# A change to a kernel

A Trainium2 kernel in raw Bass. Each change is traced through the code before it is run; then its result is given, and at the end why.

## The kernel

This version passes the check below.

~~~python
from contextlib import ExitStack
import concourse.bass as bass
from concourse import mybir
ALU = mybir.AluOpType
ACT = mybir.ActivationFunctionType
AX = mybir.AxisListType
F32 = mybir.dt.float32
F32R = mybir.dt.float32r
P = 128
C = P // 2
WA = WB = 0
WQ, WK = WA, WA + C
NORM_W, NORM_B, BIAS_QK = P, P + 1, P + 2
VAL_T = P + 3
OUT_W = VAL_T + P
BIAS_O, BIAS_V = OUT_W + P, OUT_W + P + 1
LAYER_COLS = OUT_W + P + 2
EPS = (1e-5, 1e-6)
HEAD = 2
LAYERS = 2
RING = 3
CHUNKS = 4
QUARTER = P // 4
NEIGHBOUR = [lane ^ 1 for lane in range(32)]
def attention_pair(nc, x, layer_params, consts, out):
    B, _, HALF = x.shape
    N = 2 * HALF
    TILES = N // P
    UNITS = LAYERS * B
    LAST = UNITS - 1
    SCALE = float(C) ** -0.5
    JS = HALF // P
    POOL_ADDS = TILES - 2
    with ExitStack() as ctx:
        def sb(name, shape, dt=F32):
            return ctx.enter_context(nc.sbuf_tensor(name, shape, dt))
        def psum(name, shape):
            return ctx.enter_context(nc.psum_tensor(name, shape, F32))
        def sem(name):
            return ctx.enter_context(nc.semaphore(name))
        xs = sb("xs", [P, (LAYERS + 1) * B * HALF])
        layer = [sb(f"layer{n}", [P, LAYER_COLS]) for n in range(LAYERS)]
        wvo = [sb(f"wvo{n}", [P, P]) for n in range(LAYERS)]
        out_const = [sb(f"out_const{n}", [P, 1]) for n in range(LAYERS)]
        bias_q = [sb(f"bias_q{n}", [P, 1]) for n in range(LAYERS)]
        bias_k = [sb(f"bias_k{n}", [P, 1]) for n in range(LAYERS)]
        const_sb = sb("const_sb", [P, 2 * P])
        ident = const_sb[:, 0:P]
        ones = sb("ones", [P, C])
        ones_r = sb("ones_r", [P, P], F32R)
        minus_half = sb("minus_half", [P, 1])
        warm = sb("warm", [P, 1])
        stats = sb("stats", [P, 24])
        moments = sb("moments", [P, 2])
        neg_mean = sb("neg_mean", [P, 1])
        var_eps = sb("var_eps", [P, 1])
        rstd = sb("rstd", [P, 1])
        gain = sb("gain", [P, UNITS])
        shift = sb("shift", [P, UNITS])
        h = sb("h", [P, HALF])
        q_hi = [sb(f"q_hi{b}", [P, HALF], F32R) for b in range(RING)]
        q_lo = [sb(f"q_lo{b}", [P, HALF], F32R) for b in range(RING)]
        keys = [sb(f"keys{b}", [P, 2 * N], F32R) for b in range(RING)]
        full_q = sb("full_q", [P, HALF])
        full_k = sb("full_k", [P, HALF])
        q_row = [sb(f"q_row{b}", [P, HALF], F32R) for b in range(2)]
        vals = [sb(f"vals{b}", [P, HALF]) for b in range(RING)]
        part_max = [sb(f"part_max{b}", [P, 2 * TILES]) for b in range(2)]
        neg_max = sb("neg_max", [P, TILES])
        max_cols = sb("max_cols", [P, TILES * C])
        max_rows = sb("max_rows", [TILES, P], F32R)
        probs = [sb(f"probs{t}", [P, N]) for t in range(TILES)]
        prob_sum = [sb(f"prob_sum{b}", [P, N]) for b in range(2)]
        attn = [sb(f"attn{b}", [P, HALF]) for b in range(2)]
        quarter_rden = sb("quarter_rden", [P, HALF // 2])
        rden = sb("rden", [P, HALF])
        ps_scores = [psum(f"ps_scores{b}", [P, N]) for b in range(2)]
        ps_max = psum("ps_max", [P, N])
        ps_attn = psum("ps_attn", [P, HALF])
        ps_misc = psum("ps_misc", [P, HALF])
        x_in = [sem(f"x_in{b}") for b in range(B)]
        params_in = [sem(f"params_in{n}") for n in range(LAYERS)]
        consts_in = sem("consts_in")
        ones_set = sem("ones_set")
        half_set = sem("half_set")
        ones_r_set = sem("ones_r_set")
        wvo_zero = sem("wvo_zero")
        rows_zero = sem("rows_zero")
        cols_zero = sem("cols_zero")
        biases_set = sem("biases_set")
        setup_mm = sem("setup_mm")
        setup_done = sem("setup_done")
        stat_step = sem("stat_step")
        var_ready = sem("var_ready")
        rstd_ready = sem("rstd_ready")
        gain_ready = sem("gain_ready")
        affine_ready = sem("affine_ready")
        h_ready = sem("h_ready")
        proj_mm = sem("proj_mm")
        q_hi_done = sem("q_hi_done")
        k_hi_done = sem("k_hi_done")
        q_full = sem("q_full")
        k_full = sem("k_full")
        q_lo_done = sem("q_lo_done")
        k_lo_done = sem("k_lo_done")
        first_k_hi = sem("first_k_hi")
        head_q_lo = sem("head_q_lo")
        head_k_lo = sem("head_k_lo")
        v_mm = sem("v_mm")
        v_copied = sem("v_copied")
        x_biased = sem("x_biased")
        hi_swapped = [sem(f"hi_swapped{b}") for b in range(RING)]
        lo_swapped = [sem(f"lo_swapped{b}") for b in range(RING)]
        max_mm = sem("max_mm")
        max_done = sem("max_done")
        max_joined = sem("max_joined")
        max_turned = sem("max_turned")
        max_staged = sem("max_staged")
        row_in = [sem(f"row_in{b}") for b in range(2)]
        scores_mm = sem("scores_mm")
        exp_done = sem("exp_done")
        pv_mm = sem("pv_mm")
        first_added = sem("first_added")
        added = sem("added")
        late_added = sem("late_added")
        den_mm = sem("den_mm")
        attn_copied = sem("attn_copied")
        quarter_done = sem("quarter_done")
        rden_in = sem("rden_in")
        rden_done = sem("rden_done")
        normed = sem("normed")
        final_done = sem("final_done")
        stored = sem("stored")
        def slot(unit):
            return slice(unit * HALF, (unit + 1) * HALF)
        def chunk(c):
            return slice(c * HALF // CHUNKS, (c + 1) * HALF // CHUNKS)
        def halves():
            return (slice(0, HALF), slice(HALF, N))
        def ring_count(unit):
            return 32 * (unit // RING + 1)
        def last_row(unit):
            return 32 * (unit // 2) if unit % 2 == 0 else 32 * (unit // 2 + 1)
        def low_count(later, head, unit):
            return (head, unit + 1) if unit < HEAD else (later, unit + 1 - HEAD)
        def quarter(q):
            return slice(q * QUARTER, (q + 1) * QUARTER)
        HI, LO = slice(0, HALF), slice(HALF, N)
        HI_X, LO_X = slice(N, N + HALF), slice(N + HALF, 2 * N)
        LATE = prob_sum[(LAST + 1) % 2]
        EARLY = 4
        block = ctx.enter_context(nc.Block())
        @block.sync
        def _(sp):
            for b in range(B):
                sp.dma_start(xs[:, slot(b)], x[b]).then_inc(x_in[b], 16)
            def swap_hi(u):
                t = keys[u % RING]
                sp.wait_ge(k_hi_done if u else first_k_hi, u if u else 1)
                sp.dma_start(t[0:C, HI_X].bitcast(F32), t[C:P, HI].bitcast(F32)).then_inc(hi_swapped[u % RING], 16)
                sp.dma_start(t[C:P, HI_X].bitcast(F32), t[0:C, HI].bitcast(F32)).then_inc(hi_swapped[u % RING], 16)
            def swap_lo(u):
                t = keys[u % RING]
                sp.wait_ge(*low_count(k_lo_done, head_k_lo, u))
                sp.dma_start(t[0:C, LO_X].bitcast(F32), t[C:P, LO].bitcast(F32)).then_inc(lo_swapped[u % RING], 16)
                sp.dma_start(t[C:P, LO_X].bitcast(F32), t[0:C, LO].bitcast(F32)).then_inc(lo_swapped[u % RING], 16)
            def place_rows(u):
                sp.wait_ge(max_staged, u + 1)
                if u == 1:
                    sp.wait_ge(rows_zero, 1)
                for n in range(2):
                    row = q_row[u % 2][n * C:n * C + 1, :].bitcast(F32).rearrange("p (t n) -> p t n", t=JS)
                    sp.dma_start(row, max_rows[n * JS:(n + 1) * JS, :].bitcast(F32)).then_inc(row_in[u % 2], 16)
            def spread_rden(u):
                sp.wait_ge(quarter_done, 2 * u + 2)
                if u:
                    sp.wait_ge(normed, u)
                for q in (0, 2):
                    for block in (q, q + 1):
                        sp.dma_start(rden[quarter(block), 0:HALF // 2],
                                     quarter_rden[quarter(q), :]).then_inc(rden_in, 16)
            def store(image, parts):
                unit = UNITS - B + image
                for part in range(parts):
                    sp.wait_ge(final_done, unit + 1 + part)
                    cols = slice(part * HALF // parts, (part + 1) * HALF // parts)
                    at = (unit + B) * HALF
                    sp.dma_start(out[image, :, cols], xs[:, at + cols.start:at + cols.stop]).then_inc(stored, 16)
            for u in range(2):
                swap_hi(u)
                swap_lo(u)
            for w in range(UNITS):
                if w:
                    spread_rden(w - 1)
                if w + 2 < UNITS:
                    swap_hi(w + 2)
                    swap_lo(w + 2)
                if w + 1 < UNITS:
                    place_rows(w + 1)
                if w > B:
                    store(w - 1 - B, 1)
            store(B - 1, CHUNKS)
            sp.wait_ge(stored, 16 * (B - 1 + CHUNKS))
        @block.gpsimd
        def _(pool):
            pool.memset(ones[:, :], 1.0).then_inc(ones_set, 1)
            pool.memset(minus_half[:, :], -0.5).then_inc(half_set, 1)
            for n in range(LAYERS):
                pool.memset(wvo[n][:, :], 0.0).then_inc(wvo_zero, 1)
            pool.memset(max_cols[:, :], 0.0).then_inc(cols_zero, 1)
            pool.memset(ones_r[:, :].bitcast(F32), 1.0).then_inc(ones_r_set, 1)
            def root(u):
                pool.wait_ge(var_ready, u + 1)
                if u:
                    pool.wait_ge(gain_ready, u)
                pool.tensor_tensor(rstd[:, :], var_eps[:, :], minus_half[:, :], ALU.pow).then_inc(rstd_ready, 1)
            def low_parts(u):
                pool.wait_ge(q_hi_done, u + 1)
                pool.wait_ge(q_full, u + 1)
                pool.tensor_tensor(q_lo[u][:, :], full_q[:, :], q_hi[u][:, :].bitcast(F32),
                                   ALU.subtract).then_inc(head_q_lo, 1)
                if u:
                    pool.wait_ge(k_hi_done, u)
                else:
                    pool.wait_ge(first_k_hi, 1)
                pool.wait_ge(k_full, u + 1)
                pool.tensor_tensor(keys[u][:, LO], full_k[:, :], keys[u][:, HI].bitcast(F32),
                                   ALU.subtract).then_inc(head_k_lo, 1)
            def add(u, t):
                pool.wait_ge(exp_done, TILES * u + t + 1)
                if t == 2:
                    pool.wait_ge(first_added, u + 1)
                else:
                    pool.wait_ge(added, POOL_ADDS * u + t - 2)
                total = prob_sum[u % 2]
                pool.tensor_tensor(total[:, :], total[:, :], probs[t][:, :], ALU.add).then_inc(added, 1)
            def finish(u):
                a = attn[u % 2]
                pool.wait_ge(rden_in, 128 * (u + 1))
                pool.wait_ge(attn_copied, u + 1)
                pool.tensor_tensor(a[:, :], a[:, :], rden[:, :], ALU.mult).then_inc(normed, 1)
                pool.wait_ge(normed, u + 1)
                pool.wait_ge(x_biased, u + 1)
                pool.tensor_tensor(xs[:, slot(u + B)], a[:, :], xs[:, slot(u)], ALU.add).then_inc(final_done, 1)
            def finish_last(u):
                a = attn[u % 2]
                at = (u + B) * HALF
                pool.wait_ge(attn_copied, u + 1)
                for c in range(CHUNKS):
                    cols = chunk(c)
                    pool.wait_ge(rden_done, c + 1)
                    pool.tensor_tensor(a[:, cols], a[:, cols], rden[:, cols], ALU.mult).then_inc(normed, 1)
                    pool.wait_ge(normed, u + c + 1)
                    pool.tensor_tensor(xs[:, at + cols.start:at + cols.stop], a[:, cols],
                                       xs[:, u * HALF + cols.start:u * HALF + cols.stop],
                                       ALU.add).then_inc(final_done, 1)
            pool.wait_ge(half_set, 1)
            root(0)
            pool.memset(q_row[1][:, :].bitcast(F32), 0.0).then_inc(rows_zero, 1)
            root(1)
            low_parts(0)
            low_parts(1)
            root(2)
            for w in range(UNITS):
                for t in range(2, TILES if w < LAST else EARLY):
                    add(w, t)
                    if t == 4 and w:
                        finish(w - 1)
                    if t == 5 and B - 1 <= w + 3 < UNITS:
                        root(w + 3)
                if w == LAST:
                    finish(w - 1)
            pool.wait_ge(x_biased, UNITS)
            finish_last(LAST)
        @block.scalar
        def _(act):
            act.dma_start(layer[0][:, :], layer_params[0]).then_inc(params_in[0], 16)
            act.dma_start(layer[1][:, :], layer_params[1]).then_inc(params_in[1], 16)
            act.dma_start(const_sb[:, :], consts).then_inc(consts_in, 16)
            act.wait_ge(half_set, 1)
            act.activation(warm[:, :], minus_half[:, :], ACT.Exp)
            def spread_biases(n):
                act.wait_ge(params_in[n], 16)
                for rows in (slice(0, C), slice(C, P)):
                    act.activation(bias_q[n][rows, :], layer[n][0:C, BIAS_QK:BIAS_QK + 1], ACT.Copy)
                    mm = act.activation(bias_k[n][rows, :], layer[n][C:P, BIAS_QK:BIAS_QK + 1], ACT.Copy)
                mm.then_inc(biases_set, 1)
            def apply_norm(u):
                act.wait_ge(affine_ready, u + 1)
                if u:
                    act.wait_ge(v_mm, u)
                act.activation(h[:, :], xs[:, slot(u)], ACT.Identity, bias=shift[:, u:u + 1],
                               scale=gain[:, u:u + 1]).then_inc(h_ready, 1)
            def high_q(u):
                act.wait_ge(biases_set, u // B + 1)
                act.wait_ge(proj_mm, u + 1)
                act.activation(q_hi[u % RING][:, :], ps_scores[0][:, HI], ACT.Identity,
                               bias=bias_q[u // B][:, :]).then_inc(q_hi_done, 1)
            def high_k(u):
                act.activation(keys[u % RING][:, HI], ps_scores[0][:, LO], ACT.Identity,
                               bias=bias_k[u // B][:, :]).then_inc(k_hi_done, 1)
            def whole_q(u):
                if u:
                    act.wait_ge(head_q_lo, u)
                act.activation(full_q[:, :], ps_scores[0][:, HI], ACT.Identity,
                               bias=bias_q[u // B][:, :]).then_inc(q_full, 1)
            def whole_k(u):
                if u:
                    act.wait_ge(head_k_lo, u)
                else:
                    act.wait_ge(first_k_hi, 1)
                act.activation(full_k[:, :], ps_scores[0][:, LO], ACT.Identity,
                               bias=bias_k[u // B][:, :]).then_inc(k_full, 1)
            def copy_v(u):
                act.wait_ge(v_mm, u + 1)
                act.activation(vals[u % RING][:, :], ps_misc[:, :], ACT.Copy).then_inc(v_copied, 1)
            def bias_x(u):
                act.wait_ge(setup_done, u // B + 1)
                act.wait_ge(h_ready, u + 1)
                act.activation(xs[:, slot(u)], xs[:, slot(u)], ACT.Identity,
                               bias=out_const[u // B][:, :]).then_inc(x_biased, 1)
            def stage_first(u):
                act.wait_ge(max_turned, u + 1)
                act.activation(q_row[u % 2][:, :], ps_misc[:, :], ACT.Copy).then_inc(max_staged, 1)
            def stage_max(u):
                if u > 1:
                    act.wait_ge(row_in[(u - 1) % 2], last_row(u - 1))
                act.wait_ge(max_turned, u + 1)
                act.activation(max_rows[:, :], ps_misc[0:TILES, 0:P], ACT.Copy).then_inc(max_staged, 1)
            def exp(u, t):
                act.wait_ge(scores_mm, TILES * u + t + 1)
                if u:
                    act.wait_ge(pv_mm, TILES * (u - 1) + t + 1)
                    if t < 2:
                        act.wait_ge(first_added, u)
                    else:
                        act.wait_ge(added, POOL_ADDS * (u - 1) + t - 1)
                act.activation(probs[t][:, :], ps_scores[t % 2][:, :], ACT.Exp, scale=SCALE).then_inc(exp_done, 1)
            def copy_attn(u):
                act.wait_ge(pv_mm, TILES * (u + 1))
                if u >= 2:
                    act.wait_ge(final_done, u - 1)
                act.activation(attn[u % 2][:, :], ps_attn[:, :], ACT.Copy).then_inc(attn_copied, 1)
            def spread_rden(u):
                act.wait_ge(quarter_done, 2 * u + 2)
                if u:
                    act.wait_ge(normed, u)
                for q in (1, 3):
                    for block in (q - 1, q):
                        act.dma_start(rden[quarter(block), HALF // 2:HALF],
                                      quarter_rden[quarter(q), :]).then_inc(rden_in, 16)
            apply_norm(0)
            spread_biases(0)
            high_q(0)
            whole_q(0)
            whole_k(0)
            copy_v(0)
            apply_norm(1)
            bias_x(0)
            spread_biases(1)
            high_q(1)
            high_k(1)
            whole_q(1)
            whole_k(1)
            copy_v(1)
            bias_x(1)
            stage_first(0)
            for w in range(UNITS):
                prep = w + 2 < UNITS
                exp(w, 0)
                exp(w, 1)
                if prep:
                    apply_norm(w + 2)
                if w:
                    copy_attn(w - 1)
                exp(w, 2)
                exp(w, 3)
                if prep:
                    high_q(w + 2)
                    high_k(w + 2)
                    bias_x(w + 2)
                if w:
                    spread_rden(w - 1)
                if prep:
                    copy_v(w + 2)
                exp(w, 4)
                exp(w, 5)
                if w + 1 < UNITS:
                    stage_max(w + 1)
                exp(w, 6)
                exp(w, 7)
            copy_attn(LAST)
        @block.vector
        def _(dve):
            STEPS = 6
            def own_stats(u):
                if u >= B:
                    dve.wait_ge(final_done, u - B + 1)
                else:
                    dve.wait_ge(x_in[u], 16)
                dve.bn_stats(stats[:, 0:6], xs[:, slot(u)]).then_inc(stat_step, 1)
            def group_stats(u):
                base = STEPS * u
                dve.wait_ge(stat_step, base + 1)
                dve.stream_shuffle(stats[:, 6:12], stats[:, 0:6], NEIGHBOUR).then_inc(stat_step, 1)
                dve.wait_ge(stat_step, base + 2)
                dve.tensor_copy(stats[0:C, 12:24], stats[C:P, 0:12]).then_inc(stat_step, 1)
                dve.tensor_copy(stats[C:P, 12:24], stats[0:C, 0:12]).then_inc(stat_step, 1)
                dve.wait_ge(stat_step, base + 4)
                dve.bn_aggr(moments[:, :], stats[:, :]).then_inc(stat_step, 1)
                dve.wait_ge(stat_step, base + 5)
                if u:
                    dve.wait_ge(rstd_ready, u)
                dve.tensor_scalar(var_eps[:, :], moments[:, 1:2], EPS[u // B], None, ALU.add).then_inc(var_ready, 1)
                dve.tensor_scalar(neg_mean[:, :], moments[:, 0:1], -1.0, None, ALU.mult).then_inc(stat_step, 1)
            def affine(u):
                base = STEPS * u
                p = layer[u // B]
                dve.wait_ge(params_in[u // B], 16)
                dve.wait_ge(rstd_ready, u + 1)
                dve.tensor_scalar(gain[:, u:u + 1], rstd[:, :], p[:, NORM_W:NORM_W + 1], None,
                                  ALU.mult).then_inc(gain_ready, 1)
                dve.wait_ge(gain_ready, u + 1)
                dve.wait_ge(stat_step, base + 6)
                dve.tensor_scalar(shift[:, u:u + 1], neg_mean[:, :], gain[:, u:u + 1], p[:, NORM_B:NORM_B + 1],
                                  ALU.mult, ALU.add).then_inc(affine_ready, 1)
            def high_k_first(u):
                dve.wait_ge(biases_set, 1)
                dve.wait_ge(proj_mm, u + 1)
                dve.tensor_scalar(keys[u % RING][:, HI], ps_scores[0][:, LO], bias_k[u // B][:, :], None,
                                  ALU.add).then_inc(first_k_hi, 1)
            def low_q(u):
                dve.wait_ge(q_hi_done, u + 1)
                dve.scalar_tensor_tensor(out=q_lo[u % RING][:, :], in0=ps_scores[0][:, HI],
                                         scalar=bias_q[u // B][:, :], in1=q_hi[u % RING][:, :].bitcast(F32),
                                         op0=ALU.add, op1=ALU.subtract).then_inc(q_lo_done, 1)
            def low_k(u):
                dve.wait_ge(k_hi_done, u)
                dve.scalar_tensor_tensor(out=keys[u % RING][:, LO], in0=ps_scores[0][:, LO],
                                         scalar=bias_k[u // B][:, :], in1=keys[u % RING][:, HI].bitcast(F32),
                                         op0=ALU.add, op1=ALU.subtract).then_inc(k_lo_done, 1)
            def part(u, m, ps=ps_max):
                crossed, j = divmod(m, JS)
                at = 2 * j + crossed
                dve.wait_ge(max_mm, TILES * u + m + 1)
                dve.tensor_reduce(part_max[u % 2][:, at:at + 2 * JS + 1:2 * JS],
                                  ps[:, :].rearrange("p (g n) -> p g n", g=2), AX.X, ALU.max,
                                  negate=True).then_inc(max_done, 1)
            def join(u, joined):
                dve.wait_ge(max_done, TILES * (u + 1))
                if u > 1:
                    dve.wait_ge(max_turned, u)
                dve.tensor_reduce(joined, part_max[u % 2][:, :].rearrange("p (t s) -> p t s", s=2),
                                  AX.X, ALU.min).then_inc(max_joined, 1)
            def first_add(u):
                dve.wait_ge(exp_done, TILES * u + 2)
                if u >= 2:
                    dve.wait_ge(den_mm, u - 1)
                dve.tensor_tensor(prob_sum[u % 2][:, :], probs[0][:, :], probs[1][:, :],
                                  ALU.add).then_inc(first_added, 1)
            def reciprocal(u, c):
                cols = slice(c * P, (c + 1) * P)
                if c == 0:
                    dve.wait_ge(den_mm, u + 1)
                    if u:
                        dve.wait_ge(rden_in, 128 * u)
                dve.reciprocal(quarter_rden[:, cols], ps_misc[:, cols]).then_inc(quarter_done, 1)
            def setup(n):
                dve.wait_ge(setup_mm, n + 1)
                dve.wait_ge(params_in[n], 16)
                dve.wait_ge(wvo_zero, n + 1)
                for half in range(2):
                    rows = slice(half * C, half * C + C)
                    dve.tensor_copy(wvo[n][rows, half * C:half * C + C], ps_attn[rows, 0:C])
                dve.tensor_scalar(out_const[n][:, :], ps_attn[:, C:C + 1],
                                  layer[n][:, BIAS_O:BIAS_O + 1], None, ALU.add).then_inc(setup_done, 1)
            def add_late(t):
                dve.wait_ge(exp_done, TILES * LAST + t + 1)
                if t == EARLY + 1:
                    dve.wait_ge(den_mm, LAST)
                    first = probs[EARLY]
                else:
                    dve.wait_ge(late_added, t - EARLY - 1)
                    first = LATE
                dve.tensor_tensor(LATE[:, :], first[:, :], probs[t][:, :], ALU.add).then_inc(late_added, 1)
            own_stats(0)
            group_stats(0)
            affine(0)
            setup(0)
            own_stats(1)
            group_stats(1)
            high_k_first(0)
            affine(1)
            setup(1)
            part(0, 0, ps_max)
            part(0, 1, ps_scores[1])
            part(0, 2, ps_max)
            part(0, 3, ps_scores[1])
            part(0, 4, ps_max)
            part(0, 5, ps_scores[1])
            part(0, 6, ps_max)
            part(0, 7, ps_scores[1])
            dve.wait_ge(cols_zero, 1)
            join(0, max_cols[:, ::C])
            part(1, 0)
            own_stats(2)
            group_stats(2)
            part(1, 1)
            affine(2)
            for w in range(UNITS):
                prep = w + 2 < UNITS
                nxt = w + 1 < UNITS
                if B <= w + 2 < UNITS:
                    own_stats(w + 2)
                    group_stats(w + 2)
                if nxt:
                    part(w + 1, 2)
                if B <= w + 2 < UNITS:
                    affine(w + 2)
                if nxt:
                    part(w + 1, 3)
                first_add(w)
                if nxt:
                    part(w + 1, 4)
                    part(w + 1, 5)
                if w:
                    reciprocal(w - 1, 0)
                    reciprocal(w - 1, 1)
                if prep:
                    low_q(w + 2)
                    low_k(w + 2)
                if nxt:
                    part(w + 1, 6)
                    part(w + 1, 7)
                    join(w + 1, neg_max[:, :])
                if w == 0:
                    own_stats(3)
                    group_stats(3)
                    affine(3)
                if prep:
                    part(w + 2, 0)
                    part(w + 2, 1)
                if w == LAST:
                    for t in range(EARLY + 1, TILES - 1):
                        add_late(t)
            dve.wait_ge(normed, LAST)
            dve.wait_ge(den_mm, UNITS)
            for c in range(CHUNKS):
                dve.reciprocal(rden[:, chunk(c)], ps_misc[:, chunk(c)]).then_inc(rden_done, 1)
        @block.tensor
        def _(pe):
            def keep_warm(times, ps=ps_scores[1]):
                for _ in range(times):
                    pe.matmul(ps[0:C, 0:C], ones[:, :], ones[:, :], start=True, stop=True)
            def project(u):
                p = layer[u // B]
                pe.wait_ge(h_ready, u + 1)
                first, second = slice(0, C), slice(C, P)
                q, k = ps_scores[0][:, HI], ps_scores[0][:, LO]
                pe.matmul(q[first, :], p[first, WQ:WQ + C], h[first, :], start=True, stop=True)
                pe.matmul(q[second, :], p[second, WQ:WQ + C], h[second, :], start=True, stop=True)
                pe.matmul(k[second, :], p[first, WK:WK + C], h[first, :], start=True, stop=True)
                pe.matmul(k[first, :], p[second, WK:WK + C], h[second, :], start=True, stop=True).then_inc(proj_mm, 1)
            def project_v(u):
                for j in range(JS):
                    cols = slice(j * P, (j + 1) * P)
                    mm = pe.matmul(ps_misc[:, cols], h[:, cols], wvo[u // B][:, :], start=True, stop=True)
                mm.then_inc(v_mm, 1)
            def partial_max(u, m, ps=ps_max):
                crossed, j = divmod(m, JS)
                q, k = q_hi[u % RING], keys[u % RING]
                if m == 0:
                    pe.wait_ge(q_hi_done, u + 1)
                    pe.wait_ge(k_hi_done if u else first_k_hi, u if u else 1)
                if m == JS:
                    pe.wait_ge(hi_swapped[u % RING], ring_count(u))
                tile, side = slice(j * P, (j + 1) * P), HI_X if crossed else HI
                pe.matmul(ps[:, HI], q[0:C, tile], k[0:C, side], start=True, stop=True)
                pe.matmul(ps[:, LO], q[C:P, tile], k[C:P, side], start=True, stop=True).then_inc(max_mm, 1)
            def turn_first(u):
                pe.wait_ge(max_joined, u + 1)
                for j in range(JS):
                    cols = slice(j * P, (j + 1) * P)
                    for n in range(2):
                        at = (n * JS + j) * C
                        mm = pe.matmul(ps_misc[n * C:(n + 1) * C, cols], max_cols[:, at:at + C], ident,
                                       start=True, stop=True)
                mm.then_inc(max_turned, 1)
            def turn_max(u):
                pe.wait_ge(max_joined, u + 1)
                pe.transpose(ps_misc[0:TILES, 0:P], neg_max[:, :], ident).then_inc(max_turned, 1)
            def scores(u, t):
                q, ql, k, row = q_hi[u % RING], q_lo[u % RING], keys[u % RING], q_row[u % 2]
                if t == 0:
                    pe.wait_ge(lo_swapped[u % RING], ring_count(u))
                    pe.wait_ge(*low_count(q_lo_done, head_q_lo, u))
                g = TILES * u + t
                if g >= 2:
                    pe.wait_ge(exp_done, g - 1)
                ps = ps_scores[t % 2]
                n, j = divmod(t, JS)
                a, b = (1 - n) * N + j * P, n * N + j * P
                top, low = slice(0, C), slice(C, P)
                left, right = ps[:, HI], ps[:, LO]
                pe.matmul(left, k[top, a:a + P], q[top, :], start=True, stop=False)
                pe.matmul(right, k[low, b:b + P], q[low, :], start=True, stop=False)
                pe.matmul(left, k[top, a:a + P], ql[top, :], start=False, stop=False)
                pe.matmul(right, k[low, b:b + P], ql[low, :], start=False, stop=False)
                pe.matmul(left, k[top, a + HALF:a + HALF + P], q[top, :], start=False, stop=False)
                pe.matmul(right, k[low, b + HALF:b + HALF + P], q[low, :], start=False, stop=False)
                if t == 0:
                    if u:
                        pe.wait_ge(row_in[u % 2], last_row(u))
                    else:
                        pe.wait_ge(max_staged, 1)
                pe.matmul(left, ones_r[top, :], row[top, :], start=False, stop=True)
                pe.matmul(right, ones_r[low, :], row[low, :], start=False, stop=True).then_inc(scores_mm, 1)
            def values(u, t):
                if t == 0:
                    pe.wait_ge(v_copied, u + 1)
                    if u:
                        pe.wait_ge(attn_copied, u)
                pe.wait_ge(exp_done, TILES * u + t + 1)
                n, j = divmod(t, JS)
                v = vals[u % RING][:, j * P + n * C:j * P + n * C + C]
                for half, cols in enumerate(halves()):
                    mm = pe.matmul(ps_attn[half * C:(half + 1) * C, :], v, probs[t][:, cols],
                                   start=(t == 0), stop=(t == TILES - 1))
                mm.then_inc(pv_mm, 1)
            def denominators(u):
                pe.wait_ge(added, POOL_ADDS * (u + 1))
                for q in range(4):
                    mm = pe.matmul(ps_misc[q * QUARTER:(q + 1) * QUARTER, 0:HALF // 2], ones[:, 0:QUARTER],
                                   prob_sum[u % 2][:, q * HALF // 2:(q + 1) * HALF // 2], start=True, stop=True)
                mm.then_inc(den_mm, 1)
            def denominators_last(part):
                if part == 0:
                    pe.wait_ge(quarter_done, 2 * LAST)
                    pe.wait_ge(added, POOL_ADDS * LAST + EARLY - 2)
                elif part == 1:
                    pe.wait_ge(late_added, TILES - EARLY - 2)
                else:
                    pe.wait_ge(exp_done, TILES * UNITS)
                summed = (prob_sum[LAST % 2], LATE, probs[TILES - 1])[part]
                for half, cols in enumerate(halves()):
                    mm = pe.matmul(ps_misc[half * C:(half + 1) * C, :], ones[:, :], summed[:, cols],
                                   start=(part == 0), stop=(part == 2))
                if part == 2:
                    mm.then_inc(den_mm, 1)
            def setup(n):
                p = layer[n]
                pe.wait_ge(params_in[n], 16)
                pe.matmul(ps_attn[:, 0:C], p[0:C, VAL_T:VAL_T + P], p[0:C, OUT_W:OUT_W + C], start=True, stop=True)
                pe.matmul(ps_attn[:, C:C + 1], p[0:C, OUT_W:OUT_W + P], p[0:C, BIAS_V:BIAS_V + 1],
                          start=True, stop=True).then_inc(setup_mm, 1)
            pe.wait_ge(ones_set, 1)
            keep_warm(16)
            setup(0)
            keep_warm(8)
            project(0)
            pe.wait_ge(setup_done, 1)
            project_v(0)
            setup(1)
            partial_max(0, 0, ps_max)
            partial_max(0, 1, ps_scores[1])
            for m in range(2, 5):
                pe.wait_ge(max_done, m - 1)
                partial_max(0, m, (ps_max, ps_scores[1])[m % 2])
            pe.wait_ge(q_full, 1)
            pe.wait_ge(k_full, 1)
            project(1)
            pe.wait_ge(max_done, 4)
            partial_max(0, 5, ps_scores[1])
            pe.wait_ge(v_copied, 1)
            project_v(1)
            pe.wait_ge(max_done, 5)
            partial_max(0, 6, ps_max)
            pe.wait_ge(max_done, 6)
            partial_max(0, 7, ps_scores[1])
            pe.wait_ge(consts_in, 16)
            pe.wait_ge(v_copied, 2)
            pe.wait_ge(max_done, 7)
            partial_max(1, 0)
            turn_first(0)
            pe.wait_ge(q_full, 2)
            pe.wait_ge(k_full, 2)
            pe.wait_ge(ones_r_set, 1)
            scores(0, 0)
            scores(0, 1)
            pe.wait_ge(max_done, TILES + 1)
            partial_max(1, 1)
            for w in range(UNITS):
                prep = w + 2 < UNITS
                nxt = w + 1 < UNITS
                def next_max(m):
                    if m < TILES and nxt:
                        pe.wait_ge(max_done, TILES * (w + 1) + m)
                        partial_max(w + 1, m)
                    elif m >= TILES and prep:
                        pe.wait_ge(max_done, TILES * (w + 2) + m - TILES)
                        partial_max(w + 2, m - TILES)
                next_max(2)
                if w:
                    scores(w, 0)
                    scores(w, 1)
                next_max(3)
                if w:
                    values(w - 1, 6)
                    values(w - 1, 7)
                next_max(4)
                scores(w, 2)
                scores(w, 3)
                next_max(5)
                if w:
                    pe.wait_ge(max_staged, w + 1)
                    denominators(w - 1)
                if prep:
                    pe.wait_ge(exp_done, TILES * w + 3)
                    project(w + 2)
                values(w, 0)
                values(w, 1)
                if prep:
                    if w:
                        pe.wait_ge(quarter_done, 2 * w)
                    project_v(w + 2)
                next_max(6)
                if prep:
                    pe.wait_ge(q_lo_done, w + 1)
                    pe.wait_ge(k_lo_done, w + 1)
                scores(w, 4)
                scores(w, 5)
                next_max(7)
                values(w, 2)
                values(w, 3)
                next_max(8)
                if nxt:
                    if prep:
                        pe.wait_ge(v_copied, w + 3)
                    else:
                        pe.wait_ge(quarter_done, 2 * w)
                    turn_max(w + 1)
                scores(w, 6)
                scores(w, 7)
                next_max(9)
                values(w, 4)
                values(w, 5)
            denominators_last(0)
            values(LAST, 6)
            denominators_last(1)
            denominators_last(2)
            values(LAST, 7)
def pack_layer(np, wq, wk, bq, bk, v_rows, o_cols, bv, bo, norm_w, norm_b):
    C = wq.shape[0]
    p = np.zeros((P, LAYER_COLS), wq.dtype)
    for half, at in enumerate((WA, WB)):
        rows = slice(half * C, half * C + C)
        p[rows, at:at + C] = wq
        p[rows, at + C:at + P] = wk
        p[rows, NORM_W] = norm_w
        p[rows, NORM_B] = norm_b
        p[rows, BIAS_QK] = (bq, bk)[half]
        p[rows, BIAS_O] = bo
        p[0:C, VAL_T + half * C:VAL_T + half * C + C] = v_rows
        p[0:C, OUT_W + half * C:OUT_W + half * C + C] = o_cols
    p[0:C, BIAS_V] = bv
    return p
def kernel(**inputs):
    import numpy as np
    import concourse.bacc as bacc
    from concourse.bass_utils import run_bass_kernel_spmd
    a = {k: np.asarray(v) for k, v in inputs.items()}
    x = a["x"]
    B, C, H, W = x.shape
    half = H * W // 2
    xh = np.ascontiguousarray(x.reshape(B, C, 2, half).transpose(0, 2, 1, 3).reshape(B, 2 * C, half))
    g0 = lambda n: a["L0_conv_" + n]
    g1 = lambda n: a["L1_conv_" + n]
    layers = np.stack([
        pack_layer(np, g0("Wq"), g0("Wk"), g0("bq"), g0("bk"), g0("Wv").T, g0("Wo"), g0("bv"), g0("bo"),
                   g0("norm_w"), g0("norm_b")),
        pack_layer(np, g1("wq").T, g1("wk").T, g1("bq"), g1("bk"), g1("wv"), g1("wo").T, g1("bv"), g1("bo"),
                   g1("gamma"), g1("beta")),
    ])
    per_group = C // 32
    group = np.arange(P) % C // per_group
    consts = np.concatenate([np.eye(P), (group[:, None] == group[None, :]) / (4 * per_group)], 1).astype(np.float32)
    nc = bacc.Bacc("TRN2", target_bir_lowering=False, num_devices=1)
    arrays = {"x_dram": xh, "layers_dram": layers, "consts_dram": consts}
    aps = [nc.dram_tensor(k, v.shape, F32, kind="ExternalInput").ap() for k, v in arrays.items()]
    out = nc.dram_tensor("out_dram", xh.shape, F32, kind="ExternalOutput").ap()
    attention_pair(nc, *aps, out)
    r = run_bass_kernel_spmd(nc, [arrays], core_ids=[0])
    got = r.results[0]["out_dram"]
    return got.reshape(B, 2, C, half).transpose(0, 2, 1, 3).reshape(B, C, H, W)
~~~

## The check

Each version is built for the chip and then run in the instruction-level simulator with its race detector on. The run must end, and the outputs must be finite and agree with the reference within bounds. A version can fail by a data race, a semaphore race, a deadlock, NaN or inf, wrong values, a read of memory that it has not written, or a refusal by the build. The simulator fills memory that was never written with NaN and refuses most reads of bytes that still belong to an earlier tile. The race detector takes semaphore waits and drains, with what follows from them, as order. Queue order serves between TensorE's matmuls and transposes, except in the row-tile case below; on another engine it does not order a compute instruction's write after an earlier compute instruction's read, whatever the distance. It also counts as data races, when nothing orders them, two engines on one PSUM bank and 32-partition quadrant, reads included; two matmuls from different row tiles of one tiling mode into one bank and quadrant; and two Pool instructions in which different Q7 cores both read or both write the same 16 partitions, the cores being counted from each operand's start partition. A wait on an engine's compute instruction covers its earlier compute instructions. Most reads of SBUF or PSUM bytes last written under another tensor's name are refused, padding included.

## Change 1, to the kernel above

~~~diff
--- before.py
+++ after.py
@@ -266,7 +266,9 @@
                     add(w, t)
                     if t == 4 and w:
                         finish(w - 1)
-                    if t == 5 and B - 1 <= w + 3 < UNITS:
+                    if t == 2 and w == 0:
+                        root(3)
+                    if t == 5 and B <= w + 3 < UNITS:
                         root(w + 3)
                 if w == LAST:
                     finish(w - 1)
@@ -371,7 +373,7 @@
                 exp(w, 1)
                 if prep:
                     apply_norm(w + 2)
-                if w:
+                if w > 1:
                     copy_attn(w - 1)
                 exp(w, 2)
                 exp(w, 3)
@@ -385,10 +387,13 @@
                     copy_v(w + 2)
                 exp(w, 4)
                 exp(w, 5)
-                if w + 1 < UNITS:
+                if 0 < w < LAST:
                     stage_max(w + 1)
                 exp(w, 6)
                 exp(w, 7)
+                if w == 0:
+                    copy_attn(0)
+                    stage_max(1)
             copy_attn(LAST)
         @block.vector
         def _(dve):
@@ -507,7 +512,22 @@
             group_stats(2)
             part(1, 1)
             affine(2)
-            for w in range(UNITS):
+            first_add(0)
+            part(1, 2)
+            own_stats(3)
+            group_stats(3)
+            part(1, 3)
+            low_q(2)
+            low_k(2)
+            part(1, 4)
+            affine(3)
+            part(1, 5)
+            part(1, 6)
+            part(1, 7)
+            join(1, neg_max[:, :])
+            part(2, 0)
+            part(2, 1)
+            for w in range(1, UNITS):
                 prep = w + 2 < UNITS
                 nxt = w + 1 < UNITS
                 if B <= w + 2 < UNITS:
@@ -523,9 +543,8 @@
                 if nxt:
                     part(w + 1, 4)
                     part(w + 1, 5)
-                if w:
-                    reciprocal(w - 1, 0)
-                    reciprocal(w - 1, 1)
+                reciprocal(w - 1, 0)
+                reciprocal(w - 1, 1)
                 if prep:
                     low_q(w + 2)
                     low_k(w + 2)
@@ -533,10 +552,6 @@
                     part(w + 1, 6)
                     part(w + 1, 7)
                     join(w + 1, neg_max[:, :])
-                if w == 0:
-                    own_stats(3)
-                    group_stats(3)
-                    affine(3)
                 if prep:
                     part(w + 2, 0)
                     part(w + 2, 1)
@@ -549,9 +564,12 @@
                 dve.reciprocal(rden[:, chunk(c)], ps_misc[:, chunk(c)]).then_inc(rden_done, 1)
         @block.tensor
         def _(pe):
-            def keep_warm(times, ps=ps_scores[1]):
+            def keep_warm(times, ps=ps_attn):
                 for _ in range(times):
-                    pe.matmul(ps[0:C, 0:C], ones[:, :], ones[:, :], start=True, stop=True)
+                    pe.matmul(ps[0:C, 2 * P:2 * P + C], ones[:, :], ones[:, :], start=True, stop=True)
+            def max_after(parts, u, m):
+                pe.wait_ge(max_done, parts)
+                partial_max(u, m)
             def project(u):
                 p = layer[u // B]
                 pe.wait_ge(h_ready, u + 1)
@@ -654,18 +672,21 @@
                 pe.matmul(ps_attn[:, C:C + 1], p[0:C, OUT_W:OUT_W + P], p[0:C, BIAS_V:BIAS_V + 1],
                           start=True, stop=True).then_inc(setup_mm, 1)
             pe.wait_ge(ones_set, 1)
-            keep_warm(16)
+            keep_warm(16, ps_scores[1])
             setup(0)
-            keep_warm(8)
+            keep_warm(8, ps_scores[1])
             project(0)
             pe.wait_ge(setup_done, 1)
             project_v(0)
             setup(1)
             partial_max(0, 0, ps_max)
             partial_max(0, 1, ps_scores[1])
+            pe.wait_ge(setup_done, 2)
             for m in range(2, 5):
+                keep_warm(4)
                 pe.wait_ge(max_done, m - 1)
                 partial_max(0, m, (ps_max, ps_scores[1])[m % 2])
+            keep_warm(2)
             pe.wait_ge(q_full, 1)
             pe.wait_ge(k_full, 1)
             project(1)
@@ -675,53 +696,78 @@
             project_v(1)
             pe.wait_ge(max_done, 5)
             partial_max(0, 6, ps_max)
+            keep_warm(4)
             pe.wait_ge(max_done, 6)
             partial_max(0, 7, ps_scores[1])
+            keep_warm(4)
             pe.wait_ge(consts_in, 16)
             pe.wait_ge(v_copied, 2)
-            pe.wait_ge(max_done, 7)
-            partial_max(1, 0)
+            max_after(7, 1, 0)
+            keep_warm(4)
             turn_first(0)
             pe.wait_ge(q_full, 2)
             pe.wait_ge(k_full, 2)
             pe.wait_ge(ones_r_set, 1)
             scores(0, 0)
             scores(0, 1)
-            pe.wait_ge(max_done, TILES + 1)
-            partial_max(1, 1)
-            for w in range(UNITS):
+            max_after(TILES + 1, 1, 1)
+            scores(0, 2)
+            scores(0, 3)
+            max_after(TILES + 2, 1, 2)
+            values(0, 0)
+            values(0, 1)
+            pe.wait_ge(exp_done, 3)
+            project(2)
+            max_after(TILES + 3, 1, 3)
+            values(0, 2)
+            project_v(2)
+            values(0, 3)
+            max_after(TILES + 4, 1, 4)
+            pe.wait_ge(q_lo_done, 1)
+            pe.wait_ge(k_lo_done, 1)
+            scores(0, 4)
+            scores(0, 5)
+            max_after(TILES + 5, 1, 5)
+            scores(0, 6)
+            scores(0, 7)
+            max_after(TILES + 6, 1, 6)
+            values(0, 4)
+            values(0, 5)
+            max_after(TILES + 7, 1, 7)
+            values(0, 6)
+            values(0, 7)
+            pe.wait_ge(v_copied, 3)
+            turn_max(1)
+            max_after(2 * TILES, 2, 0)
+            max_after(2 * TILES + 1, 2, 1)
+            for w in range(1, UNITS):
                 prep = w + 2 < UNITS
                 nxt = w + 1 < UNITS
                 def next_max(m):
                     if m < TILES and nxt:
-                        pe.wait_ge(max_done, TILES * (w + 1) + m)
-                        partial_max(w + 1, m)
+                        max_after(TILES * (w + 1) + m, w + 1, m)
                     elif m >= TILES and prep:
-                        pe.wait_ge(max_done, TILES * (w + 2) + m - TILES)
-                        partial_max(w + 2, m - TILES)
+                        max_after(TILES * (w + 2) + m - TILES, w + 2, m - TILES)
                 next_max(2)
-                if w:
-                    scores(w, 0)
-                    scores(w, 1)
+                scores(w, 0)
+                scores(w, 1)
                 next_max(3)
-                if w:
+                if w > 1:
                     values(w - 1, 6)
                     values(w - 1, 7)
                 next_max(4)
                 scores(w, 2)
                 scores(w, 3)
                 next_max(5)
-                if w:
-                    pe.wait_ge(max_staged, w + 1)
-                    denominators(w - 1)
+                pe.wait_ge(max_staged, w + 1)
+                denominators(w - 1)
                 if prep:
                     pe.wait_ge(exp_done, TILES * w + 3)
                     project(w + 2)
                 values(w, 0)
                 values(w, 1)
                 if prep:
-                    if w:
-                        pe.wait_ge(quarter_done, 2 * w)
+                    pe.wait_ge(quarter_done, 2 * w)
                     project_v(w + 2)
                 next_max(6)
                 if prep:
~~~

### Trace

1. Hunks in order.
- Pool: `root(3)` moves from (w=0, t=5) to (w=0, t=2); the later guard becomes `B <= w + 3`. Touches rstd, var_ready, gain_ready.
- ACT: `copy_attn(0)` and `stage_max(1)` move behind `exp(0, 7)`. Touches ps_attn, ps_misc, max_rows, max_staged.
- DVE: trip w=0 is unrolled; stats(3), low_q/low_k(2) and affine(3) come earlier. The reciprocal guard goes.
- PE: `keep_warm` defaults to `ps_attn[0:C, 256:320]`; new calls follow a new `setup_done >= 2` wait. `max_after` is a helper.
- PE: trip w=0 is unrolled and reordered and includes values(0,6), values(0,7). The loop starts at w=1.

2. Constants. The shapes are not printed. `exp(w, 7)` implies TILES=8, so N=1024, HALF=512, JS=4, POOL_ADDS=6. Is B=4? The passing guard `B - 1 <= w + 3` must yield root(3) at w=0, since DVE's `affine(3)` waits on it, so B<=4. DVE's `B <= w + 2` must not repeat unit 3's stats at w=1, so B>=4. Hence B=4, UNITS=8. The new guard gives roots 4 to 7 at w=1..4, and root(3) is issued once.

3. keep_warm. `ps_attn` is [128, 512] fp32, 2 KiB per partition, one bank; columns 256:320 are in range, also for ps_scores[1]. Operands are `ones`, set before `ones_set`. Does it collide with DVE's `setup(n)` reading ps_attn? `keep_warm(16)` and `keep_warm(8)` go to ps_scores[1], which DVE first reads in part(0,1) after `max_mm >= 2`. All ps_attn calls follow `setup_done >= 2`, raised by the last instruction of setup(1), covering its copies. That wait is reachable: DVE's setup(1) needs setup_mm=2 (issued earlier), high_k_first(0) needs proj_mm=1, and root(1) precedes low_parts on Pool.

4. keep_warm and row tiles. K=128 means full-row mode, as in `values`. PE `setup(1)` (K=64) wrote the bank earlier but is ordered through setup_mm and setup_done. The last keep_warm(4) precedes turn_first(0), and values(0,0) has `start=True` on both halves, so no accumulation group is open when warm-up matmuls clear bits.

5. Deadlock walk of unit 0, PE order.
- scores(0,0/1) need max_staged=1 from stage_first(0), as before. max_after(9,1,1) needs part(1,0), which DVE issues after join(0).
- scores(0,2) needs exp_done>=1; scores(0,3) needs exp_done>=2. ACT then runs apply_norm(2): affine_ready=3 needs affine(2), behind part(1,1), whose matmul is already issued. root(2) precedes the Pool adds. exp(0,2), exp(0,3) follow.
- max_after(10,1,2) needs part(1,1), done. DVE: first_add(0) (exp_done>=2), part(1,2), stats(3) with `rstd_ready >= 3` from root(2), giving var_ready=4.
- project(2): exp_done>=3, h_ready=3. max_after(11,1,3) needs part(1,2). project_v(2), values(0,3) with exp_done>=4.
- max_after(12,1,4) needs part(1,3). low_q(2) needs q_hi_done=3, low_k(2) k_hi_done=2; ACT issues both after exp(0,3) with proj_mm=3.
- DVE part(1,4), then affine(3) with rstd_ready>=4. Pool: add(0,2) needs exp_done>=3 and first_added=1; root(3) needs var_ready=4 and gain_ready=3. All are met without later PE work.
- ACT copy_v(2) needs v_mm=3, met; exp(0,4..7) follow scores(0,4..7). max_after 13, 14, 15 follow parts (1,4), (1,5), (1,6).
- values(0,7) gives pv_mm=8, copy_attn(0) runs. turn_max(1) needs join(1), after part(1,7). stage_max(1) follows, then SP place_rows(1) with max_staged>=2; SP's earlier swap_hi(2)/swap_lo(2) need k_hi_done=2, k_lo_done=1, met.
- max_after(16,2,0), (17,2,1), loop w=1: scores(1,0) waits on row_in[1]>=32. No cycle appears.

6. ps_scores[0]. project(2) overwrites it after exp_done>=3, so exp(0,2) has read it. scores(0,4) waits on q_lo_done=1, k_lo_done=1, which follow high_q(2), high_k(2). ACT and DVE readers: low_q reads bank HI after q_hi_done, low_k reads bank LO after k_hi_done; these are different banks. Row tiles: scores(0,4) after project(2) is ordered through q_lo_done. project(2)'s `k[second]` from rows 0:64 and `k[first]` from rows 64:128 enter the LO bank after scores(0,2)'s low tile, ordered by exp_done>=3.

7. ps_misc. project_v(2) has lost the position after several waits; is stage_first(0)'s read finished? scores(0,0) waited on max_staged>=1, and copy_v(1) was covered by `v_copied >= 2`. It reads h after project(2)'s h_ready=3 and wvo[0] after setup_done. turn_max(1) waits on v_copied>=3. denominators(0) waits on max_staged>=2, now unconditional at w=1. apply_norm(3) waits on v_mm>=3 before overwriting h. This chain closes.

8. ps_max. Each max_after(TILES+m,1,m) waits until part(1,m-1) finished reading: part(u,m) raises max_done to 8u+m+1, so part(1,m-1) gives 8+m. max_after(7,1,0) follows part(0,6); (16,2,0) follows part(1,7). DVE's part order is unchanged, so counts keep one meaning.

9. ps_attn and attn. copy_attn(0) waits on pv_mm>=8. values(1,0) waits on attn_copied>=1. Order of pv_mm increments stays 0..7 per unit; `if w > 1` avoids a repeat on PE and ACT. finish(0) waits on attn_copied>=1. Is attn_copied=2 possible early? copy_attn(1) sits at w=2; the thresholds stay monotone on one engine.

10. Stats scratch. own_stats(3) overwrites `stats[:, 0:6]`, read by group_stats(2); its `stat_step >= base+5` wait covers those reads. bn_aggr(3) overwrites moments, read by var_eps(2) and neg_mean(2); affine(2) waited on stat_step>=18. neg_mean(3) overwrites what shift(2) read: is shift(2) complete? group_stats(3) waits on stat_step>=19, raised by bn_stats(3), a later DVE instruction that covers shift(2). var_eps(3) waits on rstd_ready>=3. root(3) overwrites rstd after gain_ready>=3. affine(3) waits on stat_step>=24. own_stats(4) at w=2 follows these waits.

11. Other DVE moves. first_add(0) ahead of part(1,2) touches prob_sum[0], first written there. low_q(2), low_k(2) write fresh ring slot 2. part(1,·) writes part_max[1], join(1) waits on max_done>=16; part(2,0) rewrites part_max[0], read by join(0), and join(1)'s wait on a later instruction covers that. neg_max's first write is join(1), read by turn_max(1) after max_joined=2.

12. probs and max_rows. exp(1,t) waits on pv_mm>=t+1 and on first_added or added, unchanged. Pool's `added` counts are unaffected by the moved root. stage_max(1) is the first write of max_rows; stage_max(2) waits on row_in[1]>=32. reciprocal(0,·) at w=1 waits on den_mm=1 as before. Does ACT's order at w=1 stall? exp(1,0) follows stage_max(1), which scores(1,0) needs anyway.

13. ps_scores[1]. scores(0,1) overwrites it after part(0,7): turn_first waited on max_joined=1, and join(0) waited on max_done>=8.

14. Weighing. No cycle, missing wait or unwritten read was found. The riskiest new access is keep_warm writing the ps_attn bank that DVE's setup(1) reads; `pe.wait_ge(setup_done, 2)` closes it, and values(0,0)'s `start=True` discards its result. Next is project_v(2) on ps_misc, closed by `max_staged >= 1` in scores(0,0). The version should pass.

Verdict before the run: it passes the check (chance of passing: 88 in 100).

### Result

The version passed the check.

## Why change 1 passed

A near version failed with a data race:

~~~text
PsumBankConflict: PSUM bank conflict (core 0): DVE READ(ps_attn) and the earlier PE WRITE(ps_attn) both use PSUM bank 6, partitions 0-31, and nothing orders them: the earlier instruction is PE instruction #26 and engine DVE is only synchronized with PE instructions through #18.
Prior Instruction I-1295 :  PE Matmult out=[dt.float32@ps_attn_set+256:[[512, 64], [1, 64]]] in=[dt.float32@ones_set:[[64, 128], [1, 64]], dt.float32@ones_set:[[64, 128], [1, 64]]] start_tensor_calc=True stop_tensor_calc=True tile_size=(128, 64) tile_position=(0, 0) 
[cut]
~~~

From that version to this one (the hunks that bear on the fault; 6 others are left out):

~~~diff
--- before.py
+++ after.py
@@ -668,7 +673,7 @@
                           start=True, stop=True).then_inc(setup_mm, 1)
             pe.wait_ge(ones_set, 1)
-            keep_warm(16)
+            keep_warm(16, ps_scores[1])
             setup(0)
-            keep_warm(8)
+            keep_warm(8, ps_scores[1])
             project(0)
             pe.wait_ge(setup_done, 1)
@@ -677,4 +682,5 @@
             partial_max(0, 0, ps_max)
             partial_max(0, 1, ps_scores[1])
+            pe.wait_ge(setup_done, 2)
             for m in range(2, 5):
                 keep_warm(4)
~~~

The most exposed place was the new default `ps=ps_attn` of `keep_warm`. `ps_attn` is [128, 512] fp32, one 2 KiB bank, and DVE's `setup(n)` reads columns 0:65 of it.

The check counts two engines on one bank and quadrant as a race. The Trainium skill page "PSUM — Partial Sum Buffer" states that this raises a collision error even on disjoint columns. Writing at 256:320 therefore gives no protection.

In the near version `keep_warm(8)` wrote `ps_attn` right after PE's `setup(0)`. Its message names a matmul of `ones` into `ps_attn_set+256`, PE instruction #26, while DVE is synchronized only through #18. Sixteen warm-ups plus two setup matmuls make 18, the one that raises `setup_mm`, and eight more make 26. The reader is in DVE's `setup(0)`, whose only wait on PE is `setup_mm >= 1`.

This version sends `keep_warm(16, ps_scores[1])` and `keep_warm(8, ps_scores[1])` to another tensor. DVE first reads that tensor in `part(0, 1, ps_scores[1])` after `max_mm >= 2`, as in the starting kernel. `pe.wait_ge(setup_done, 2)` now stands before the first `keep_warm(4)`, so the reads of `setup(1)` finish before any warm-up writes the bank. No run of a version lacking only that wait is shown. The simulator pass settles nothing about the chip.

The trace in hindsight. The forecast was right, and step 3 decided it. It checked that the first two warm-ups go to `ps_scores[1]` and that every `ps_attn` warm-up follows `setup_done >= 2`. The near version's conflict confirms this as the real risk. Step 14 names only the wait, while the near run failed on the `keep_warm(8)` target.

Step 7 says project_v(2) "has lost the position after several waits". That holds for two waits, `max_done >= 12` and `max_done >= 13`, which now come after it and which guard `ps_max`. For `ps_misc` the old code at w=0 had no `quarter_done` wait and relied on the same `max_staged >= 1` and `v_copied >= 2`.

Step 2 inferred TILES=8 and B=4 from unprinted shapes; the message's row step of 512 agrees with HALF=512. The pass settles the deadlock walk of step 5 for the simulator.

To carry over. When filler matmuls are moved to another PSUM tensor, check every call that takes the new default against each VectorE or ScalarE access of that bank and quadrant, and find the semaphore that orders them; disjoint columns do not separate them.
